# A change to a kernel

A Trainium2 kernel in Tile for eight cores. Each change is traced through the code before it is run; then its result is given, and at the end why.

## The inputs

The reference program's inputs, by name, type and shape, before any split over the cores:

~~~text
L0_attn_x: bfloat16 [8, 1024, 256]
L0_attn_W_kv_down: bfloat16 [256, 128]
L0_attn_W_k_up: bfloat16 [128, 256]
L0_attn_W_v_up: bfloat16 [128, 256]
L0_attn_W_q: bfloat16 [256, 256]
L0_attn_W_q_rope: bfloat16 [256, 32]
L0_attn_W_k_rope: bfloat16 [128, 32]
L0_attn_W_o: bfloat16 [256, 256]
L0_ffn_wqkv: bfloat16 [2, 256, 1536]
L0_ffn_q_scale: bfloat16 [2, 64]
L0_ffn_k_scale: bfloat16 [2, 64]
L0_ffn_wo: bfloat16 [2, 512, 256]
L0_ffn_ln_g: bfloat16 [2, 256]
L0_ffn_ln_b: bfloat16 [2, 256]
L0_ffn_w1: bfloat16 [2, 256, 1364]
L0_ffn_b1: bfloat16 [2, 1364]
L0_ffn_w2: bfloat16 [2, 682, 256]
L0_ffn_b2: bfloat16 [2, 256]
~~~

## The kernel

This version passes the check below.

~~~python
import math
from contextlib import ExitStack
import numpy as np
import ml_dtypes
from concourse import mybir
import concourse.bass as bass
from concourse.libnrt import logical_to_physical_core_id, get_dma_mask_from_physical, PhysicalAddress
BF = mybir.dt.bfloat16
F32 = mybir.dt.float32
I32 = mybir.dt.int32
A = mybir.ActivationFunctionType
O = mybir.AluOpType
AX = mybir.AxisListType
PSUM = bass.MemoryType.PSUM
NBLK, W, D = 8, 1024, 256
NC_ = 4
C = 256
HT = 114
HID = 682
LNS = 40
S1S = 1.0 / math.sqrt(48.0)
NEGBIG = -3.0e38
SAFE_BOUND = 60.0
LNSET = "natural_log_exp_and_others"
NOSYNC = mybir.DependencyInfo(mybir.DependencyClass.NoSync, mybir.DependencyReason.DATA)
def input_shard_spec():
    return {"L0_attn_x": (("core_a", "core_b", "hbm"), None, None)}
def _bf(a):
    return np.ascontiguousarray(a.astype(ml_dtypes.bfloat16))
CM_ID, CM_SH, CM_CA, CM_EB, CM_QE, CM_RE, CM_S4, CM_N = 0, 128, 256, 384, 512, 544, 576, 1088
def _consts():
    t = np.arange(W, dtype=np.float64)
    inv = 1.0 / 10000.0 ** (np.arange(0, 32, 2) / 32.0)
    fr = np.outer(inv, t)
    c16, s16 = np.cos(fr), np.sin(fr)
    rope = np.stack([np.concatenate([c16] * 4, 0), np.concatenate([s16] * 4, 0)], 1)
    half = np.arange(0, 64, 2, dtype=np.float64)
    inv = 1.0 / 10000.0 ** (half / 64.0)
    fr = np.outer(inv, t)
    base = (half + 0.4 * 64) / (1.4 * 64)
    sc = base[:, None] ** ((t[None, :] - W // 2) / 64.0)
    c, s = np.cos(fr), np.sin(fr)
    xp = np.stack([c * sc, s * sc, c / sc, s / sc], 1)
    xp = np.concatenate([xp] * 4, 0)
    cm = np.zeros((128, CM_N), np.float64)
    cm[:, CM_ID:CM_ID + 128] = np.eye(128)
    cm[:, CM_SH:CM_SH + 128] = np.eye(128, k=1)
    cm[127, CM_CA] = 1.0
    for p in range(128):
        cm[p, CM_EB + 32 * (p // 32):CM_EB + 32 * (p // 32) + 32] = 1.0
    for t_ in range(2):
        for p in range(128):
            cm[p, CM_QE + 16 * t_ + 8 * t_ + p // 16] = 1.0
    cm[0:32, CM_RE:CM_RE + 16] = 1.0
    cm[32:64, CM_RE + 16:CM_RE + 32] = 1.0
    for h in range(4):
        cm[h, CM_S4 + 128 * h:CM_S4 + 128 * h + 128] = 1.0
    return _bf(rope), _bf(xp), _bf(cm)
class Act:
    def __init__(self, tc, sc):
        self.tc, self.sc = tc, sc
        self.reset()
    def reset(self):
        self.head, self.seg, self.pending = None, [], False
    def rec(self, r):
        ins = r.ins
        if self.pending and self.seg:
            for i in self.seg:
                self.tc.add_manual_dep(ins, i.name, NOSYNC, reason="act order")
            self.head, self.seg, self.pending = ins, [ins], False
        else:
            self.pending = False
            if self.head is not None:
                self.tc.add_manual_dep(ins, self.head.name, NOSYNC, reason="act order")
            self.seg.append(ins)
        return r
    def fence(self):
        self.pending = True
    def act(self, *a, **k):
        return self.rec(self.sc.activation(*a, **k))
    def copy(self, *a, **k):
        return self.sc.copy(*a, **k)
def kernel(tc, ins, outs):
    nc = tc.nc
    v, g, sc, pe, sy = nc.vector, nc.gpsimd, nc.scalar, nc.tensor, nc.sync
    act = Act(tc, sc)
    out = outs[0]
    pid = nc.partition_id()
    rope_np, xp_np, cm_np = _consts()
    rope_d = nc.inline_tensor(rope_np, name="rope_tab")
    xp_d = nc.inline_tensor(xp_np, name="xpos_tab")
    cm_d = nc.inline_tensor(cm_np, name="cmat")
    es = ExitStack()
    pool = lambda name, bufs, **k: es.enter_context(tc.tile_pool(name=name, bufs=bufs, **k))
    cst = pool("cst", 1)
    psS = pool("psS", 2, space=PSUM)
    psM = pool("psM", 4, space=PSUM)
    def mm(shape=(128, 512), dt=F32, nm="mm"):
        return psM.tile(list(shape), dt, name=nm, tag="mm")
    early = tc.tile_pool(name="early", bufs=1)
    ea = early.__enter__()
    X = cst.tile([128, NBLK, D], BF, name="X")
    xr = ins["L0_attn_x"][0].rearrange("(b p) d -> p b d", p=128)
    cm = cst.tile([128, CM_N], BF, name="cm")
    wkd = ea.tile([128, 2, 128], BF, name="wkd")
    wqr = ea.tile([128, 2, 64], BF, name="wqr")
    wkr = ea.tile([128, 64], BF, name="wkr")
    wq = ea.tile([128, 2, 256], BF, name="wq")
    wku = ea.tile([128, 256], BF, name="wku")
    rope = ea.tile([64, 2, W], BF, name="rope")
    wvu = ea.tile([128, 256], BF, name="wvu")
    qsr = ea.tile([1, 4, 64], BF, name="qsr")
    xp = ea.tile([128, 4, W], BF, name="xp")
    wo0 = cst.tile([128, 2, 256], BF, name="wo_s1")
    b1r = ea.tile([1, 2, 1364], BF, name="b1r")
    b2r = ea.tile([1, 2, 256], BF, name="b2r")
    lgb = ea.tile([4, 256], BF, name="lgb")
    wst, LW = [], [{}, {}]
    wkv_r = [ins["L0_ffn_wqkv"][l].rearrange("(k p) c -> p k c", p=128) for l in range(2)]
    sc.dma_start(out=cm[:], in_=cm_d[:, :])
    sy.dma_start(out=X[:, 0:4], in_=xr[:, 0:4])
    sy.dma_start(out=X[:, 4:8], in_=xr[:, 4:8])
    sc.dma_start(out=wkd[:], in_=ins["L0_attn_W_kv_down"].rearrange("(k p) c -> p k c", p=128))
    sy.dma_start(out=wqr[:, :, 0:32], in_=ins["L0_attn_W_q_rope"].rearrange("(k p) c -> p k c", p=128))
    sy.dma_start(out=wkr[:, 0:32], in_=ins["L0_attn_W_k_rope"][:, :])
    sy.dma_start(out=wku[:], in_=ins["L0_attn_W_k_up"][:, :])
    sy.dma_start(out=wq[:], in_=ins["L0_attn_W_q"].rearrange("(k p) c -> p k c", p=128))
    sy.dma_start(out=rope[:], in_=rope_d[:, :, :])
    sy.dma_start(out=qsr[:, 0:2].rearrange("p l d -> p (l d)"), in_=ins["L0_ffn_q_scale"].rearrange("l d -> (l d)").unsqueeze(0))
    sy.dma_start(out=qsr[:, 2:4].rearrange("p l d -> p (l d)"), in_=ins["L0_ffn_k_scale"].rearrange("l d -> (l d)").unsqueeze(0))
    sy.dma_start(out=xp[:], in_=xp_d[:, :, :])
    sy.dma_start(out=wvu[:], in_=ins["L0_attn_W_v_up"][:, :])
    for l in range(2):
        wst.append(ea.tile([128, 2, 1024], BF, name=f"wst{l}"))
        sy.dma_start(out=wst[l][:], in_=wkv_r[l][:, :, 0:1024])
    sy.dma_start(out=b1r[:].rearrange("p l c -> p (l c)"), in_=ins["L0_ffn_b1"].rearrange("l c -> (l c)").unsqueeze(0))
    sy.dma_start(out=b2r[:].rearrange("p l c -> p (l c)"), in_=ins["L0_ffn_b2"].rearrange("l c -> (l c)").unsqueeze(0))
    sy.dma_start(out=lgb[0:2], in_=ins["L0_ffn_ln_g"][:, :])
    sy.dma_start(out=lgb[2:4], in_=ins["L0_ffn_ln_b"][:, :])
    sy.dma_start(out=wo0[:], in_=ins["L0_attn_W_o"].rearrange("(k p) c -> p k c", p=128))
    for l in range(2):
        d = LW[l]
        d["wv"] = cst.tile([128, 2, 512], BF, name=f"wv{l}")
        sy.dma_start(out=d["wv"][:], in_=wkv_r[l][:, :, 1024:1536])
        d["wo"] = cst.tile([128, 4, 256], BF, name=f"wo{l}")
        sy.dma_start(out=d["wo"][:], in_=ins["L0_ffn_wo"][l].rearrange("(k p) c -> p k c", p=128))
        d["w1"] = cst.tile([128, 2, 1364], BF, name=f"w1{l}")
        sy.dma_start(out=d["w1"][:], in_=ins["L0_ffn_w1"][l].rearrange("(k p) c -> p k c", p=128))
        d["w2"] = cst.tile([HT, 6, 256], BF, name=f"w2{l}")
        sy.dma_start(out=d["w2"][:, 0:5], in_=ins["L0_ffn_w2"][l, 0:5 * HT].rearrange("(k p) c -> p k c", p=HT))
        sy.dma_start(out=d["w2"][0:HID - 5 * HT, 5], in_=ins["L0_ffn_w2"][l, 5 * HT:HID])
    ident = cm[:, CM_ID:CM_ID + 128]
    warm = psS.tile([128, 2, 512], F32, name="warm", tag="S")
    for i in range(14):
        pe.matmul(warm[:, i % 2], lhsT=ident, rhs=cm[:, 0:512], start=True, stop=True)
    act.rec(sc.preload_act_table_set(LNSET))
    epst = cst.tile([128, 3], F32, name="epst")
    g.memset(epst[:, 0:1], 1e-5)
    g.memset(epst[:, 1:2], 0.5 * LNS * math.log(2.0))
    g.memset(epst[:, 2:3], 1e-35)
    ones = cst.tile([1, 256], BF, name="ones")
    g.memset(ones[:], 1.0)
    wqp = cst.tile([128, 2, 4, 128], BF, name="wqp")
    wkp = cst.tile([128, 4, 2, 128], BF, name="wkp")
    g.memset(wqp[:], 0.0)
    g.memset(wkp[:], 0.0)
    va = cst.tile([128, NBLK, 16, 17], BF, name="va")
    g.memset(va[:, :, :, 16:17], 1.0)
    v.tensor_scalar_mul(wqr[:, :, 32:48], wqr[:, :, 16:32], -1.0)
    v.tensor_copy(wqr[:, :, 48:64], wqr[:, :, 0:16])
    v.tensor_scalar_mul(wkr[:, 32:48], wkr[:, 16:32], -1.0)
    v.tensor_copy(wkr[:, 48:64], wkr[:, 0:16])
    def ln_rstd(p, mv, nb, nm):
        r = p.tile([128, nb], F32, name=f"rs{nm}", tag=f"rs{nm}")
        act.act(r[:], mv, A.Ln, bias=epst[:, 0:1])
        act.act(r[:], r[:], A.Exp, scale=-0.5)
        return r
    qsx = ea.tile([1, 4, 2, 4, 32], BF, name="qsx")
    for a in range(4):
        g.tensor_copy(qsx[:, a], qsr[:, a].rearrange("p (h d) -> p h d", h=2).unsqueeze(2).to_broadcast((1, 2, 4, 32)))
    QS = []
    for l in range(2):
        p = mm((128, 4), F32, "prep")
        for qk in range(2):
            for hf in range(2):
                pe.matmul(p[:, 2 * qk + hf:2 * qk + hf + 1],
                          lhsT=qsx[:, 2 * qk + l, hf].rearrange("p r d -> p (r d)"),
                          rhs=ones[:, 0:1], start=True, stop=True)
        qs = ea.tile([128, 8], F32, name=f"qs{l}")
        v.tensor_copy(qs[:, 0:4], p[:])
        v.tensor_scalar_mul(qs[:, 4:8], p[:], -1.0)
        QS.append(qs)
    xT = cst.tile([128, 2, W], BF, name="xT")
    ckv = cst.tile([128, W], BF, name="ckv")
    rp = cst.tile([64, W], BF, name="rp")
    mx = ea.tile([32, 2], F32, name="mx")
    mxk = ea.tile([32, 2], F32, name="mxk")
    for hf4 in range(2):
        cs = slice(512 * hf4, 512 * hf4 + 512)
        st = ea.tile([128, 4, 6], F32, name="st", tag=f"st{hf4}")
        mv = ea.tile([128, 4, 2], F32, name="mv", tag=f"mv{hf4}")
        for b in range(4):
            v.bn_stats(st[:, b], X[:, 4 * hf4 + b])
            v.bn_aggr(mv[:, b], st[:, b])
        r = ln_rstd(ea, mv[:, :, 1], 4, f"a{hf4}")
        xn = ea.tile([128, 4, D], BF, name="xn", tag=f"xn{hf4}")
        p = mm((128, 2, 512), BF, "tp")
        for b in range(4):
            v.tensor_scalar(xn[:, b], X[:, 4 * hf4 + b], mv[:, b, 0:1], r[:, b:b + 1], O.subtract, O.mult)
            for k in range(2):
                pe.transpose(p[:, k, b * 128:(b + 1) * 128], xn[:, b, k * 128:(k + 1) * 128], ident)
        v.tensor_copy(xT[:, :, cs], p[:])
        p = mm()
        for k in range(2):
            pe.matmul(p[:], lhsT=wkd[:, k], rhs=xT[:, k, cs], start=k == 0, stop=k == 1)
        act.copy(ckv[:, cs], p[:])
        rr = psS.tile([128, 2, 512], F32, name="rr", tag="S")
        for hf in range(2):
            for k in range(2):
                pe.matmul(rr[0:32, hf], lhsT=wqr[:, k, 32 * hf:32 * hf + 32], rhs=xT[:, k, cs], start=k == 0, stop=k == 1)
            pe.matmul(rr[32:64, hf], lhsT=wkr[:, 32 * hf:32 * hf + 32], rhs=ckv[:, cs], start=True, stop=True)
        t12 = ea.tile([64, 2, 512], BF, name="t12", tag=f"t12{hf4}")
        v.tensor_mul(t12[:], rr[0:64], rope[:, :, cs])
        v.tensor_add(rp[:, cs], t12[:, 0], t12[:, 1])
        sq = ea.tile([128, 5, 512], BF, name="sq", tag=f"sq{hf4}")
        g.tensor_mul(sq[0:64, 4], rp[:, cs], rp[:, cs])
        for t in range(2):
            p = mm()
            pe.matmul(p[:], lhsT=wku[:, t * 128:(t + 1) * 128], rhs=ckv[:, cs], start=True, stop=True)
            act.act(sq[:, 2 + t], p[:], A.Square)
            p = mm()
            for k in range(2):
                pe.matmul(p[:], lhsT=wq[:, k, t * 128:(t + 1) * 128], rhs=xT[:, k, cs], start=k == 0, stop=k == 1)
            act.act(sq[:, t], p[:], A.Square)
        for i, m_ in ((0, mx), (1, mxk)):
            p = mm((32, 512), F32, "ssq")
            for t in range(2):
                pe.matmul(p[0:16], lhsT=cm[:, CM_QE + 16 * t:CM_QE + 16 * t + 16], rhs=sq[:, 2 * i + t], start=t == 0, stop=False)
            pe.matmul(p[0:16], lhsT=cm[0:64, CM_RE + 16 * i:CM_RE + 16 * i + 16], rhs=sq[0:64, 4], start=False, stop=True)
            v.tensor_reduce(m_[0:16, hf4:hf4 + 1], p[0:16], AX.X, O.max)
    mxb = ea.tile([16, 2], BF, name="mxb")
    v.tensor_tensor(mxb[:, 0:1], mx[0:16, 0:1], mx[0:16, 1:2], O.max)
    v.tensor_tensor(mxb[:, 1:2], mxk[0:16, 0:1], mxk[0:16, 1:2], O.max)
    p = mm((1, 2, 16), F32, "fl")
    for i in range(2):
        pe.matmul(p[:, i], lhsT=mxb[:, i:i + 1], rhs=ident[0:16, 0:16], start=True, stop=True)
    fr = ea.tile([1, 64], F32, name="fr")
    v.tensor_copy(fr[:, 0:32], p[:].rearrange("p a b -> p (a b)"))
    v.tensor_mul(fr[:, 32:48], fr[:, 0:16], fr[:, 16:32])
    v.tensor_reduce(fr[:, 48:49], fr[:, 32:48], AX.X, O.max)
    v.tensor_scalar_mul(fr[:, 48:49], fr[:, 48:49], (S1S / SAFE_BOUND) ** 2)
    qs2 = ea.tile([1, 4, 64], F32, name="qs2")
    g.tensor_mul(qs2[:], qsr[:], qsr[:])
    v.tensor_reduce(fr[:, 49:53], qs2[:], AX.X, O.max)
    v.tensor_mul(fr[:, 53:55], fr[:, 49:51], fr[:, 51:53])
    v.tensor_scalar_mul(fr[:, 53:55], fr[:, 53:55], (8.0 / SAFE_BOUND) ** 2)
    v.tensor_reduce(fr[:, 55:56], fr[:, 53:55], AX.X, O.max)
    v.tensor_tensor(fr[:, 56:57], fr[:, 55:56], fr[:, 48:49], O.max)
    flag = cst.tile([1, 1], I32, name="flag")
    v.tensor_scalar(flag[:], fr[:, 56:57], 1.0, None, O.is_gt)
    for b in range(0, NBLK, 2):
        p = mm((128, 2, 256))
        for i in range(2):
            pe.matmul(p[:, i], lhsT=ckv[:, (b + i) * 128:(b + i + 1) * 128], rhs=wvu[:], start=True, stop=True)
        v.tensor_copy(va[:, b:b + 2, :, 0:16], p[:].rearrange("p b (h d) -> p b h d", d=16))
    for e in range(2):
        for k in range(2):
            v.tensor_copy(wqp[:, k, :, 64 * e:64 * e + 32], wq[:, k].rearrange("p (t e d) -> p e t d", e=2, d=32)[:, e])
        for m in range(2):
            v.tensor_copy(wkp[:, :, m, 64 * e + 16 * m:64 * e + 16 * m + 16],
                          wku[:].rearrange("p (t e m d) -> p e m t d", e=2, m=2, d=16)[:, e, m])
    for l in range(2):
        d = LW[l]
        d["wp"] = cst.tile([128, 2, 2, 2, 2, 128], BF, name=f"wp{l}")
        for k in range(2):
            for qk in range(2):
                for gr in range(2):
                    c0 = qk * 512 + gr * 256
                    v.tensor_copy(d["wp"][:, k, qk, gr].rearrange("p a (h x) -> p a h x", x=32),
                                  wst[l][:, k, c0:c0 + 256].rearrange("p (h a x) -> p a h x", a=2, x=32))
        qs = QS[l]
        tab = cst.tile([128, 2, 2, 2, W], BF, name=f"tab{l}")
        for qk in range(2):
            for hf in range(2):
                v.tensor_scalar_mul(tab[:, qk, 0, hf], xp[:, 2 * qk], qs[:, 2 * qk + hf:2 * qk + hf + 1])
                c_ = 2 * qk + hf + (4 if hf else 0)
                v.tensor_scalar_mul(tab[:, qk, 1, hf], xp[:, 2 * qk + 1], qs[:, c_:c_ + 1])
        d["tab"] = tab
        p = mm((128, 12), F32, "prep")
        b1 = cst.tile([128, 12], F32, name=f"b1{l}")
        for m in range(12):
            c0 = (m // 6) * HID + (m % 6) * HT
            sz = HT if m % 6 < 5 else HID - 5 * HT
            pe.matmul(p[0:sz, m:m + 1], lhsT=b1r[:, l, c0:c0 + sz], rhs=ones[:, 0:1], start=True, stop=True)
        for m0 in (0, 6):
            z = HID - 5 * HT
            v.tensor_copy(b1[0:HT, m0:m0 + 5], p[0:HT, m0:m0 + 5])
            v.tensor_copy(b1[0:z, m0 + 5:m0 + 6], p[0:z, m0 + 5:m0 + 6])
        d["b1"] = b1
    p = mm((128, 2, 4), BF, "prep")
    for k in range(2):
        pe.transpose(p[:, k], lgb[:, k * 128:(k + 1) * 128], ident[0:4, 0:4])
    gb = cst.tile([128, 2, 4], F32, name="gb")
    v.tensor_copy(gb[:], p[:])
    p = mm((128, 2, 256), F32, "prep")
    pe.matmul(p[:].rearrange("p a b -> p (a b)"), lhsT=ones[:, 0:128], rhs=b2r[:].rearrange("p l c -> p (l c)"), start=True, stop=True)
    b2b = cst.tile([128, 2, 256], BF, name="b2b")
    act.copy(b2b[:], p[:])
    early.__exit__(None, None, None)
    ka = cst.tile([128, 4, 2, W], BF, name="ka")
    Y = cst.tile([128, NBLK, D], BF, name="Y")
    X1 = X
    wk = pool("wk", 1, reuse_waits="tile")
    w2p = pool("w2p", 2, reuse_waits="tile")
    w3p = pool("w3p", 4, reuse_waits="tile")
    pp1 = pool("pp1", 8, reuse_waits="tile")
    pp2 = pool("pp2", 4, reuse_waits="tile")
    land = nc.dram_tensor("land", [2, 8, 128, 4 * D], BF)
    CH = [{}, {}]
    safe = [False]
    QA = {}
    def s1q(c):
        cs = slice(C * c, C * c + C)
        qa = w2p.tile([128, 4, C], BF, name="qa", tag="qa")
        QA[c] = qa
        for t0 in (0, 2):
            p = mm((128, 2, C), F32, "pq")
            for i in range(2):
                for k in range(2):
                    pe.matmul(p[:, i], lhsT=wqp[:, k, t0 + i], rhs=xT[:, k, cs], start=k == 0, stop=k == 1)
            act.copy(qa[:, t0:t0 + 2], p[:])
            yield
        for t0 in range(4):
            p = mm((128, 2, C), F32, "pk")
            for i in range(2):
                pe.matmul(p[:, i], lhsT=wkp[:, t0, i], rhs=ckv[:, cs], start=True, stop=True)
            if t0 % 2:
                act.copy(ka[:, t0, :, cs], p[:])
            else:
                v.tensor_copy(ka[:, t0, :, cs], p[:])
            yield
        for e in range(2):
            sy.dma_start(out=qa[64 * e + 32:64 * e + 64], in_=rp[0:32, cs].unsqueeze(1).to_broadcast((32, 4, C)))
            sy.dma_start(out=ka[64 * e + 32:64 * e + 64].rearrange("p t m n -> p (t m) n")[:, :, cs],
                         in_=rp[32:64, cs].unsqueeze(1).to_broadcast((32, 8, C)))
        yield
    def neg_rows(M):
        nm = w2p.tile([128, 2, 4], BF, name="nm", tag="nm")
        v.tensor_scalar_mul(nm[:], M[:], -1.0)
        p = mm((4, 2, 128), BF, "nt")
        for qb in range(2):
            pe.transpose(p[:, qb], nm[:, qb], ident)
        NM = wk.tile([128, C], BF, name="NM", tag="NM")
        v.memset(NM[:], 0.0)
        v.tensor_copy(NM[0:4], p[:].rearrange("p a b -> p (a b)"))
        return NM
    def s1_max(c, T):
        M = w2p.tile([128, 2, 4], F32, name="M1", tag="M1")
        for qb in range(2):
            n = (2 * c + qb + 1) * 128
            for e in range(2):
                for m in range(2):
                    s = psS.tile([128, 1024], F32, name="sm", tag="S")
                    for o0 in range(0, n, 512):
                        w_ = min(512, n - o0)
                        pe.matmul(s[:, o0:o0 + w_], lhsT=QA[c][64 * e:64 * e + 64, T, qb * 128:qb * 128 + 128],
                                  rhs=ka[64 * e:64 * e + 64, T, m, o0:o0 + w_], start=True, stop=True)
                    t_ = pp1.tile([128, 1024], BF, name="smt", tag="pt")
                    act.copy(t_[:, 0:n], s[:, 0:n])
                    g.affine_select(out=t_[:, n - 128:n], in_=t_[:, n - 128:n], pattern=[[-1, 128]], compare_op=O.is_ge,
                                    fill=NEGBIG, base=0, channel_multiplier=1)
                    v.tensor_reduce(M[:, qb, 2 * e + m:2 * e + m + 1], t_[:, 0:n], AX.X, O.max)
        return neg_rows(M)
    def loc_max(gr, qT, kT, prev):
        M = w2p.tile([128, 2, 4], F32, name="M1", tag="M1")
        for qb in range(2):
            js = [(kT, qb, 1)]
            if qb == 1:
                js.insert(0, (kT, 0, 0))
            elif prev:
                js.insert(0, (prev[0], 1, 0))
            n = 128 * len(js)
            for h in range(4):
                r0 = 32 * h
                s = psS.tile([128, 1024], F32, name="sm", tag="S")
                for i, (kt, kb, _) in enumerate(js):
                    for hf in range(2):
                        pe.matmul(s[:, 128 * i:128 * i + 128], lhsT=qT[r0:r0 + 32, gr, hf, qb * 128:qb * 128 + 128],
                                  rhs=kt[r0:r0 + 32, gr, hf, kb * 128:kb * 128 + 128], start=hf == 0, stop=hf == 1,
                                  tile_position=(r0, 0))
                t_ = pp1.tile([128, 1024], BF, name="smt", tag="pt")
                act.copy(t_[:, 0:n], s[:, 0:n])
                for i, (_, _, cur) in enumerate(js):
                    sg = -1 if cur else 1
                    ap = t_[:, 128 * i:128 * i + 128]
                    g.affine_select(out=ap, in_=ap, pattern=[[sg, 128]], compare_op=O.is_ge, fill=NEGBIG, base=0,
                                    channel_multiplier=-sg)
                v.tensor_reduce(M[:, qb, h:h + 1], t_[:, 0:n], AX.X, O.max)
        return neg_rows(M)
    def s4(h):
        return cm[:, CM_S4 + 128 * h:CM_S4 + 128 * h + 128]
    def s1(c):
        qa = QA[c]
        ob = wk.tile([128, 2, 256], BF, name="ob", tag="ob")
        def scores(T, m, NM):
            P = []
            for t in range(c, -1, -1):
                s = psS.tile([128, 2, 512], F32, name="s1", tag="S")
                pt = pp1.tile([128, 2, 512], BF, name="pt", tag="pt")
                for i in range(2):
                    kb = 2 * t + i
                    q0 = 128 if (t == c and i == 1) else 0
                    for e in range(2):
                        pe.matmul(s[:, e, 256 * i:256 * i + C - q0], lhsT=ka[64 * e:64 * e + 64, T, m, kb * 128:(kb + 1) * 128],
                                  rhs=qa[64 * e:64 * e + 64, T, q0:C], start=True, stop=NM is None)
                        if NM is not None:
                            pe.matmul(s[:, e, 256 * i:256 * i + C - q0], lhsT=s4(2 * e + m), rhs=NM[:, q0:C], start=False, stop=True)
                n = 512 if t < c else 384
                act.act(pt[:, :, 0:n], s[:, :, 0:n], A.Exp, scale=S1S)
                if t == c:
                    ap = pt[:].rearrange("p e (i n) -> p e i n", n=256)[:, :, :, 0:128]
                    g.affine_select(out=ap, in_=ap, pattern=[[0, 2], [0, 2], [1, 128]],
                                    compare_op=O.is_ge, fill=0.0, base=0, channel_multiplier=-1)
                P.insert(0, pt)
                yield
            return P
        def pv(T, m, P):
            o = mm((128, 2, 2, 17), F32, "o1")
            for qb in range(2):
                nk = 2 * c + qb + 1
                order = list(range(nk)) if c else list(range(nk - 1, -1, -1))
                for e in range(2):
                    for n_, kb in enumerate(order):
                        col = 256 * (kb % 2) + (128 * qb if kb < 2 * c + 1 else 0)
                        pe.matmul(o[:, qb, e], lhsT=P[kb // 2][:, e, col:col + 128],
                                  rhs=va[:, kb, 4 * T + 2 * e + m], start=n_ == 0, stop=n_ == nk - 1)
            rc = w2p.tile([128, 2, 2], F32, name="rc", tag="rc")
            v.reciprocal(rc[:], o[:, :, :, 16])
            v.tensor_mul(ob[:, :, 64 * T:64 * T + 64].rearrange("p b (e m d) -> p b e m d", e=2, d=16)[:, :, :, m], o[:, :, :, 0:16],
                         rc[:].unsqueeze(3).to_broadcast((128, 2, 2, 16)))
        todo = None
        for T in range(4):
            NM = s1_max(c, T) if safe[0] else None
            for m in range(2):
                P = yield from scores(T, m, NM)
                if todo:
                    pv(*todo)
                todo = (T, m, P)
                yield
        pv(*todo)
        yield
        p = mm((128, 2, C), BF, "tp")
        for b in range(2):
            for k in range(2):
                pe.transpose(p[:, k, b * 128:(b + 1) * 128], ob[:, b, k * 128:(k + 1) * 128], ident)
        oT = wk.tile([128, 2, C], BF, name="oT1", tag="oT1")
        v.tensor_copy(oT[:], p[:])
        p = mm((128, 2, 256))
        for b in range(2):
            for k in range(2):
                pe.matmul(p[:, b], lhsT=oT[:, k, b * 128:(b + 1) * 128], rhs=wo0[:, k], start=k == 0, stop=k == 1)
        b0 = 2 * c
        v.tensor_add(X1[:, b0:b0 + 2], p[:], X[:, b0:b0 + 2])
        st = w2p.tile([128, 2, 6], F32, name="st1", tag="st1")
        mv = w2p.tile([128, 2, 2], F32, name="mv1", tag="mv1")
        for b in range(2):
            v.bn_stats(st[:, b], X1[:, b0 + b])
            v.bn_aggr(mv[:, b], st[:, b])
        r = ln_rstd(w2p, mv[:, :, 1], 2, "b")
        for b in range(2):
            v.tensor_scalar(Y[:, b0 + b], X1[:, b0 + b], mv[:, b, 0:1], r[:, b:b + 1], O.subtract, O.mult)
        yield
    def attn(l, c):
        d = LW[l]
        cs = slice(C * c, C * c + C)
        b0 = 2 * c
        xs = w2p.tile([128, 2 * C + 1], BF, name="xs", tag=f"xs{l}")
        if c == 0:
            g.memset(xs[:, C:C + 1], 0.0)
        else:
            g.tensor_copy(xs[:, C:C + 1], CH[l]["xs"][:, 2 * C:2 * C + 1])
        CH[l]["xs"] = xs
        p = mm((128, 2, C), BF, "tp")
        for b in range(2):
            for k in range(2):
                pe.transpose(p[:, k, b * 128:(b + 1) * 128], Y[:, b0 + b, k * 128:(k + 1) * 128], ident)
        act.copy(xs[:, 0:C], p[:, 0])
        act.copy(xs[:, C + 1:2 * C + 1], p[:, 1])
        hT = [xs[:, 0:C], xs[:, C:2 * C]]
        raw = w2p.tile([128, 2, 2, 2, C], BF, name="raw", tag="raw")
        rb = w2p.tile([128, 2, 2, C], BF, name="rb", tag="rb")
        sqs = []
        for qk in range(2):
            for gr in range(2):
                p = mm((128, 2, C), F32, "pr")
                for hf in range(2):
                    for k in range(2):
                        pe.matmul(p[:, hf], lhsT=d["wp"][:, k, qk, gr, hf], rhs=hT[k], start=k == 0, stop=k == 1)
                if gr == 0:
                    act.copy(raw[:, qk, gr], p[:])
                else:
                    v.tensor_copy(raw[:, qk, gr], p[:])
                sq = w3p.tile([128, 2, C], BF, name="sq", tag="sq")
                g.tensor_mul(sq[:], raw[:, qk, gr], raw[:, qk, gr])
                sqs.append(sq)
                yield
        yield "proj"
        for qk in range(2):
            ss = mm((128, 2, C), F32, "ss")
            for gr in (1, 0):
                for hf in range(2):
                    pe.matmul(ss[:, gr], lhsT=cm[:, CM_EB:CM_EB + 128], rhs=sqs[2 * qk + gr][:, hf], start=hf == 0, stop=hf == 1)
            lnt = wk.tile([128, 2, C], F32, name="lnt", tag="lnt")
            act.act(lnt[:], ss[:], A.Ln, scale=float(2.0 ** LNS), bias=epst[:, 2:3])
            act.act(rb[:, qk], lnt[:], A.Exp, scale=-0.5, bias=epst[:, 1:2])
            v.tensor_scalar_min(rb[:, qk], rb[:, qk], 1e12)
            yield
        vt = w2p.tile([128, 2, 8, 65], BF, name="vt", tag=f"vt{l}")
        g.memset(vt[:, :, :, 64:65], 1.0)
        for b in range(2):
            p = mm()
            for k in range(2):
                pe.matmul(p[:], lhsT=hT[k][:, b * 128:(b + 1) * 128], rhs=d["wv"][:, k], start=k == 0, stop=k == 1)
            act.copy(vt[:, b, :, 0:64], p[:].rearrange("p (h d) -> p h d", d=64))
        yield
        qT = w2p.tile([128, 2, 2, C], BF, name="qT", tag="qT")
        kT = w2p.tile([128, 2, 2, C], BF, name="kT", tag=f"kT{l}")
        for qk, dst in ((0, qT), (1, kT)):
            rw = raw[:, qk]
            v.tensor_mul(rw, rw, rb[:, qk].unsqueeze(2).to_broadcast((128, 2, 2, C)))
            aa = wk.tile([128, 2, 2, C], BF, name="aa", tag="aa")
            T = d["tab"][:, qk]
            v.tensor_mul(aa[:], rw, T[:, 0, :, cs].unsqueeze(1).to_broadcast((128, 2, 2, C)))
            v.tensor_mul(rw, rw, T[:, 1, :, cs].unsqueeze(1).to_broadcast((128, 2, 2, C)))
            for hf in range(2):
                v.tensor_add(dst[:, :, hf], aa[:, :, hf], rw[:, :, 1 - hf])
            yield
        prev = CH[l].get("prev")
        CH[l]["prev"] = (kT, vt)
        on = wk.tile([128, 2, 512], BF, name="on", tag=f"on{l}")
        PT = []
        for gr in range(2):
            pts = []
            PT.append(pts)
            S = [psS.tile([128, 2, 512], F32, name="s2", tag="S") for _ in range(2)]
            jobs = [(kT, 0, 128, 0, 256), (kT, 128, 384, 128, 128)]
            if prev:
                jobs.insert(0, (prev[0], 128, 0, 0, 128))
            NM = loc_max(gr, qT, kT, prev) if safe[0] else None
            for kt, k0, o0, q0, n in jobs:
                for hf in range(2):
                    for pe_ in range(4):
                        r0 = 32 * pe_
                        lm = pe.matmul(S[pe_ // 2][:, pe_ % 2, o0:o0 + n], lhsT=kt[r0:r0 + 32, gr, hf, k0:k0 + 128],
                                  rhs=qT[r0:r0 + 32, gr, hf, q0:q0 + n], start=hf == 0, stop=hf == 1 and NM is None,
                                  tile_position=(r0, 0))
                if NM is not None:
                    for h in range(4):
                        lm = pe.matmul(S[h // 2][:, h % 2, o0:o0 + n], lhsT=s4(h), rhs=NM[:, q0:q0 + n], start=False, stop=True)
            for pr in range(2):
                s = S[pr]
                pt = pp2.tile([128, 2, 512], BF, name="pt2", tag="pt2")
                z = 0 if prev else 128
                act.act(pt[:, :, z:512], s[:, :, z:512], A.Exp, scale=8.0)
                pv = pt[:].rearrange("p e (i s n) -> p e i s n", s=2, n=128)
                ap = pv[:, :, :, 1]
                g.affine_select(out=ap, in_=ap, pattern=[[0, 2], [0, 2], [1, 128]], compare_op=O.is_ge, fill=0.0,
                                base=0, channel_multiplier=-1)
                if prev:
                    ap = pv[:, :, :, 0]
                    g.affine_select(out=ap, in_=ap, pattern=[[0, 2], [0, 2], [-1, 128]], compare_op=O.is_ge, fill=0.0,
                                    base=0, channel_multiplier=1)
                else:
                    ap = pv[:, :, 1, 0]
                    g.affine_select(out=ap, in_=ap, pattern=[[0, 2], [-1, 128]], compare_op=O.is_ge, fill=0.0,
                                    base=0, channel_multiplier=1)
                pts.append(pt)
            yield
        for gr in range(2):
            pts = PT[gr]
            for qb in range(2):
                o = mm((128, 4, 65), F32, "o2")
                for h in range(4):
                    pt = pts[h // 2][:, h % 2]
                    js = [(256 * qb + 128, vt[:, qb])]
                    if qb == 1:
                        js.insert(0, (256, vt[:, 0]))
                    elif prev:
                        js.insert(0, (0, prev[1][:, 1]))
                    for n_, (o0, vv) in enumerate(js):
                        om = pe.matmul(o[:, h], lhsT=pt[:, o0:o0 + 128], rhs=vv[:, 4 * gr + h], start=n_ == 0, stop=n_ == len(js) - 1)
                        if gr == 0 and qb == 0 and h == 0 and n_ == 0:
                            tc.add_manual_dep(om.ins, lm.ins.name, NOSYNC, reason="pe order")
                rc = w2p.tile([128, 4], F32, name="rc2", tag="rc2")
                v.reciprocal(rc[:], o[:, :, 64])
                v.tensor_mul(on[:, qb, 256 * gr:256 * gr + 256].rearrange("p (h d) -> p h d", d=64), o[:, :, 0:64],
                             rc[:].unsqueeze(2).to_broadcast((128, 4, 64)))
            yield
        oT = wk.tile([128, 4, C], BF, name="oT2", tag="oT2")
        p = mm((128, 4, C), BF, "tp")
        for b in range(2):
            for k in range(4):
                pe.transpose(p[:, k, b * 128:(b + 1) * 128], on[:, b, k * 128:(k + 1) * 128], ident)
        v.tensor_copy(oT[:], p[:])
        p = mm((128, 2, 256))
        for b in range(2):
            for k in range(4):
                pe.matmul(p[:, b], lhsT=oT[:, k, b * 128:(b + 1) * 128], rhs=d["wo"][:, k], start=k == 0, stop=k == 3)
        v.tensor_add(Y[:, b0:b0 + 2], p[:], Y[:, b0:b0 + 2])
        yield
        sh = mm((128, 2, 128), F32, "sh")
        for b in range(2):
            if b == 1:
                pb = Y[:, b0, 128:256]
            else:
                pb = CH[l].get("last")
            pe.matmul(sh[:, b], lhsT=cm[:, CM_SH:CM_SH + 128], rhs=Y[:, b0 + b, 128:256], start=True, stop=pb is None)
            if pb is not None:
                pe.matmul(sh[:, b], lhsT=cm[:, CM_CA:CM_CA + 128], rhs=pb, start=False, stop=True)
        if c < NC_ - 1:
            last = w2p.tile([128, 128], BF, name="last", tag=f"last{l}")
            g.tensor_copy(last[:], Y[:, b0 + 1, 128:256])
            CH[l]["last"] = last[:]
        st = w2p.tile([128, 2, 2, 6], F32, name="stf", tag="stf")
        mv = w2p.tile([128, 2, 2], F32, name="mvf", tag="mvf")
        for b in range(2):
            v.bn_stats(st[:, b, 0], Y[:, b0 + b, 0:128])
            v.bn_stats(st[:, b, 1], sh[:, b])
            v.bn_aggr(mv[:, b], st[:, b].rearrange("p a s -> p (a s)"))
        r = ln_rstd(w2p, mv[:, :, 1], 2, "f")
        xn = w2p.tile([128, 2, D], BF, name="xn2", tag="xn2")
        for b in range(2):
            v.tensor_scalar(xn[:, b, 0:128], Y[:, b0 + b, 0:128], mv[:, b, 0:1], r[:, b:b + 1], O.subtract, O.mult)
            v.tensor_scalar(xn[:, b, 128:256], sh[:, b], mv[:, b, 0:1], r[:, b:b + 1], O.subtract, O.mult)
        hT2 = w2p.tile([128, 2, C], BF, name="hT2", tag=f"hT2{l}")
        p = mm((128, 2, C), BF, "tp")
        for b in range(2):
            for k in range(2):
                pe.transpose(p[:, k, b * 128:(b + 1) * 128], xn[:, b, k * 128:(k + 1) * 128], ident)
        for k in range(2):
            v.tensor_scalar(hT2[:, k], p[:, k], gb[:, k, l:l + 1], gb[:, k, 2 + l:3 + l], O.mult, O.add)
        CH[l]["hT"] = hT2
        res = wk.tile([128, 2, 256], BF, name="res", tag=f"res{l}")
        g.tensor_add(res[:], Y[:, b0:b0 + 2], b2b[:, l].unsqueeze(1).to_broadcast((128, 2, 256)))
        if l == 1:
            g.tensor_add(res[:], res[:], X1[:, b0:b0 + 2])
        CH[l]["res"] = res[:]
        yield
    def ffn1(l, c):
        d = LW[l]
        hT2 = CH[l]["hT"]
        u = w2p.tile([128, 6, C], BF, name="u", tag=f"u")
        for m in range(6):
            sz = HT if m < 5 else HID - 5 * HT
            p = mm((128, 2, C), F32, "pf")
            for ag in (1, 0):
                c0 = ag * HID + m * HT
                for k in range(2):
                    pe.matmul(p[0:sz, ag], lhsT=d["w1"][:, k, c0:c0 + sz], rhs=hT2[:, k], start=k == 0, stop=k == 1)
            gl = w2p.tile([128, C], BF, name="gl", tag="gl")
            act.act(gl[0:sz], p[0:sz, 1], A.Gelu, bias=d["b1"][0:sz, 6 + m:7 + m])
            v.scalar_tensor_tensor(u[0:sz, m], p[0:sz, 0], d["b1"][0:sz, m:m + 1], gl[0:sz], O.add, O.mult)
            yield
        CH[l]["u"] = u
    def ffn2(l, c):
        d = LW[l]
        b0 = 2 * c
        u = CH[l]["u"]
        p = mm((128, 2, 256))
        for b in range(2):
            for m in range(6):
                sz = HT if m < 5 else HID - 5 * HT
                pe.matmul(p[:, b], lhsT=u[0:sz, m, b * 128:(b + 1) * 128], rhs=d["w2"][0:sz, m], start=m == 0, stop=m == 5)
        v.tensor_add((Y if l == 0 else X1)[:, b0:b0 + 2], p[:], CH[l]["res"])
        yield
    def run(*gens):
        gens = [x for x in gens if x is not None]
        while gens:
            for x in list(gens):
                if next(x, "end") == "end":
                    gens.remove(x)
    def w(gen, k=1):
        while True:
            for _ in range(k):
                if next(gen, "end") == "end":
                    return
            yield
    def gelus(*gens):
        act.fence()
        run(*gens)
        act.fence()
        act.rec(sc.preload_act_table_set(LNSET))
    def until(gen, mark):
        while True:
            x = next(gen, "end")
            if x in (mark, "end"):
                return
            yield
    def take(gen, n):
        for _ in range(n):
            if next(gen, "end") == "end":
                return
            yield
    def send(cc, ci):
        for arm in tc.SwitchCoreId([mybir.EngineType.Pool]):
            r = arm.logical % 8
            me = logical_to_physical_core_id(arm.logical, arm.node_id_4)
            if r == 0:
                if ci == 0:
                    cc.wait_entry_barrier(synchronizes=[land[:, :, :, :]])
            else:
                dst = logical_to_physical_core_id(arm.logical - r, arm.node_id_4)
                pa = PhysicalAddress.from_phys(dst, node_id=arm.node_id_4)
                cc.remote_dma(land[ci, r], X1[:, 4 * ci:4 * ci + 4].rearrange("p b d -> p (b d)"), remote_sem=cc.sems[ci],
                              pid=pa.pnc, routing_id=pa.rid, dma_engine_mask=get_dma_mask_from_physical(me, dst))
    def recv(cc):
        for arm in tc.SwitchCoreId([mybir.EngineType.Pool]):
            r = arm.logical % 8
            me = logical_to_physical_core_id(arm.logical, arm.node_id_4)
            if r == 0:
                for ci in range(2):
                    tot = sum(bin(get_dma_mask_from_physical(logical_to_physical_core_id(arm.logical + q, arm.node_id_4), me)).count("1")
                              for q in range(1, 8))
                    cc.wait_inc(cc.sems[ci], tot, acquire=[land[ci]])
    with es:
        cc = es.enter_context(tc.collective(replica_groups=[list(range(8))], shared_outs=[land[:, :, :, :]], sems=2))
        unsafe = nc.values_load(flag[0:1, 0:1], min_val=0, max_val=1)
        with tc.If(unsafe > 0) as cond:
            act.reset()
            act.rec(sc.preload_act_table_set(LNSET))
            safe[0] = True
            for c in range(NC_):
                run(s1q(c))
                run(s1(c))
            for l in range(2):
                for c in range(NC_):
                    run(attn(l, c))
                    gelus(ffn1(l, c))
                    run(ffn2(l, c))
            send(cc, 0)
            send(cc, 1)
        with cond.Else():
            act.reset()
            act.rec(sc.preload_act_table_set(LNSET))
            safe[0] = False
            CH[0].clear()
            CH[1].clear()
            run(s1q(0))
            run(s1(0), s1q(1))
            A0, A1 = attn(0, 0), None
            run(A0, w(s1(1), 2), s1q(2))
            for t in range(NC_ + 1):
                n0 = attn(0, t + 1) if t + 1 < NC_ else None
                act.fence()
                run(ffn1(0, t) if t < NC_ else None, ffn1(1, t - 1) if t > 0 else None, until(n0, "proj") if n0 else None)
                act.fence()
                act.rec(sc.preload_act_table_set(LNSET))
                run(ffn2(1, t - 1) if t > 0 else None, ffn2(0, t) if t < NC_ else None, n0, attn(1, t) if t < NC_ else None,
                    w(s1(t + 2), t + 3) if t + 2 < NC_ else None, s1q(t + 3) if t + 3 < NC_ else None)
                if t == 2:
                    send(cc, 0)
            send(cc, 1)
        act.reset()
        recv(cc)
        with tc.If(pid == 0):
            for ci in range(2):
                for r in range(8):
                    src = X1[:, 4 * ci:4 * ci + 4] if r == 0 else land[ci, r].rearrange("p (b d) -> p b d", d=D)
                    (sy if r % 2 else sc).dma_start(out=out[r, ci * 512:ci * 512 + 512].rearrange("(b p) d -> p b d", p=128), in_=src)
~~~

## The check

Each version is built for the chip and then run in the instruction-level simulator with its race detector on. The run must end, and the outputs must be finite and agree with the reference within bounds. A version can fail by a data race, a semaphore race, a deadlock, NaN or inf, wrong values, a read of memory that it has not written, or a refusal by the build. The simulator fills memory that was never written with NaN and refuses most reads of bytes that still belong to an earlier tile. Tile gives a tile its slot at its first write; tiles of one tag take their slots in the order in which the code first writes them, while other ready work may be reordered; a deadlock over slots is found when the kernel is built.

## Change 1, to the kernel above

~~~diff
--- before.py
+++ after.py
@@ -27,7 +27,7 @@
     return {"L0_attn_x": (("core_a", "core_b", "hbm"), None, None)}
 def _bf(a):
     return np.ascontiguousarray(a.astype(ml_dtypes.bfloat16))
-CM_ID, CM_SH, CM_CA, CM_EB, CM_QE, CM_RE, CM_S4, CM_N = 0, 128, 256, 384, 512, 544, 576, 1088
+CM_ID, CM_SH, CM_CA, CM_EB, CM_QE, CM_RE, CM_S4, CM_N = 0, 128, 256, 384, 512, 544, 576, 704
 def _consts():
     t = np.arange(W, dtype=np.float64)
     inv = 1.0 / 10000.0 ** (np.arange(0, 32, 2) / 32.0)
@@ -53,8 +53,7 @@
             cm[p, CM_QE + 16 * t_ + 8 * t_ + p // 16] = 1.0
     cm[0:32, CM_RE:CM_RE + 16] = 1.0
     cm[32:64, CM_RE + 16:CM_RE + 32] = 1.0
-    for h in range(4):
-        cm[h, CM_S4 + 128 * h:CM_S4 + 128 * h + 128] = 1.0
+    cm[0, CM_S4:CM_S4 + 128] = 1.0
     return _bf(rope), _bf(xp), _bf(cm)
 class Act:
     def __init__(self, tc, sc):
@@ -312,7 +311,7 @@
     X1 = X
     wk = pool("wk", 1, reuse_waits="tile")
     w2p = pool("w2p", 2, reuse_waits="tile")
-    w3p = pool("w3p", 4, reuse_waits="tile")
+    w3p = pool("w3p", 3, reuse_waits="tile")
     pp1 = pool("pp1", 8, reuse_waits="tile")
     pp2 = pool("pp2", 4, reuse_waits="tile")
     land = nc.dram_tensor("land", [2, 8, 128, 4 * D], BF)
@@ -347,12 +346,13 @@
     def neg_rows(M):
         nm = w2p.tile([128, 2, 4], BF, name="nm", tag="nm")
         v.tensor_scalar_mul(nm[:], M[:], -1.0)
-        p = mm((4, 2, 128), BF, "nt")
-        for qb in range(2):
-            pe.transpose(p[:, qb], nm[:, qb], ident)
-        NM = wk.tile([128, C], BF, name="NM", tag="NM")
+        NM = wk.tile([128, 4, C], BF, name="NM", tag="lnt")
         v.memset(NM[:], 0.0)
-        v.tensor_copy(NM[0:4], p[:].rearrange("p a b -> p (a b)"))
+        for h in range(4):
+            p = mm((1, 2, 128), BF, "nt")
+            for qb in range(2):
+                pe.transpose(p[:, qb], nm[:, qb, h:h + 1], ident)
+            v.tensor_copy(NM[0:1, h], p[:].rearrange("p a b -> p (a b)"))
         return NM
     def s1_max(c, T):
         M = w2p.tile([128, 2, 4], F32, name="M1", tag="M1")
@@ -397,8 +397,7 @@
                                     channel_multiplier=-sg)
                 v.tensor_reduce(M[:, qb, h:h + 1], t_[:, 0:n], AX.X, O.max)
         return neg_rows(M)
-    def s4(h):
-        return cm[:, CM_S4 + 128 * h:CM_S4 + 128 * h + 128]
+    s4 = cm[:, CM_S4:CM_S4 + 128]
     def s1(c):
         qa = QA[c]
         ob = wk.tile([128, 2, 256], BF, name="ob", tag="ob")
@@ -414,7 +413,7 @@
                         pe.matmul(s[:, e, 256 * i:256 * i + C - q0], lhsT=ka[64 * e:64 * e + 64, T, m, kb * 128:(kb + 1) * 128],
                                   rhs=qa[64 * e:64 * e + 64, T, q0:C], start=True, stop=NM is None)
                         if NM is not None:
-                            pe.matmul(s[:, e, 256 * i:256 * i + C - q0], lhsT=s4(2 * e + m), rhs=NM[:, q0:C], start=False, stop=True)
+                            pe.matmul(s[:, e, 256 * i:256 * i + C - q0], lhsT=s4, rhs=NM[:, 2 * e + m, q0:C], start=False, stop=True)
                 n = 512 if t < c else 384
                 act.act(pt[:, :, 0:n], s[:, :, 0:n], A.Exp, scale=S1S)
                 if t == c:
@@ -556,7 +555,7 @@
                                   tile_position=(r0, 0))
                 if NM is not None:
                     for h in range(4):
-                        lm = pe.matmul(S[h // 2][:, h % 2, o0:o0 + n], lhsT=s4(h), rhs=NM[:, q0:q0 + n], start=False, stop=True)
+                        lm = pe.matmul(S[h // 2][:, h % 2, o0:o0 + n], lhsT=s4, rhs=NM[:, h, q0:q0 + n], start=False, stop=True)
             for pr in range(2):
                 s = S[pr]
                 pt = pp2.tile([128, 2, 512], BF, name="pt2", tag="pt2")
@@ -639,16 +638,16 @@
                 pe.transpose(p[:, k, b * 128:(b + 1) * 128], xn[:, b, k * 128:(k + 1) * 128], ident)
         for k in range(2):
             v.tensor_scalar(hT2[:, k], p[:, k], gb[:, k, l:l + 1], gb[:, k, 2 + l:3 + l], O.mult, O.add)
-        CH[l]["hT"] = hT2
-        res = wk.tile([128, 2, 256], BF, name="res", tag=f"res{l}")
+        CH[l]["hT", c] = hT2
+        res = w2p.tile([128, 2, 256], BF, name="res", tag=f"res{l}")
         g.tensor_add(res[:], Y[:, b0:b0 + 2], b2b[:, l].unsqueeze(1).to_broadcast((128, 2, 256)))
         if l == 1:
             g.tensor_add(res[:], res[:], X1[:, b0:b0 + 2])
-        CH[l]["res"] = res[:]
+        CH[l]["res", c] = res[:]
         yield
     def ffn1(l, c):
         d = LW[l]
-        hT2 = CH[l]["hT"]
+        hT2 = CH[l]["hT", c]
         u = w2p.tile([128, 6, C], BF, name="u", tag=f"u")
         for m in range(6):
             sz = HT if m < 5 else HID - 5 * HT
@@ -661,17 +660,17 @@
             act.act(gl[0:sz], p[0:sz, 1], A.Gelu, bias=d["b1"][0:sz, 6 + m:7 + m])
             v.scalar_tensor_tensor(u[0:sz, m], p[0:sz, 0], d["b1"][0:sz, m:m + 1], gl[0:sz], O.add, O.mult)
             yield
-        CH[l]["u"] = u
+        CH[l]["u", c] = u
     def ffn2(l, c):
         d = LW[l]
         b0 = 2 * c
-        u = CH[l]["u"]
+        u = CH[l]["u", c]
         p = mm((128, 2, 256))
         for b in range(2):
             for m in range(6):
                 sz = HT if m < 5 else HID - 5 * HT
                 pe.matmul(p[:, b], lhsT=u[0:sz, m, b * 128:(b + 1) * 128], rhs=d["w2"][0:sz, m], start=m == 0, stop=m == 5)
-        v.tensor_add((Y if l == 0 else X1)[:, b0:b0 + 2], p[:], CH[l]["res"])
+        v.tensor_add((Y if l == 0 else X1)[:, b0:b0 + 2], p[:], CH[l]["res", c])
         yield
     def run(*gens):
         gens = [x for x in gens if x is not None]
@@ -685,6 +684,16 @@
                 if next(gen, "end") == "end":
                     return
             yield
+    def par(*gens):
+        gens = list(gens)
+        while gens:
+            for x in list(gens):
+                if next(x, "end") == "end":
+                    gens.remove(x)
+            yield
+    def chain(*gens):
+        for x in gens:
+            yield from x
     def gelus(*gens):
         act.fence()
         run(*gens)
@@ -747,18 +756,40 @@
             CH[1].clear()
             run(s1q(0))
             run(s1(0), s1q(1))
-            A0, A1 = attn(0, 0), None
-            run(A0, w(s1(1), 2), s1q(2))
-            for t in range(NC_ + 1):
-                n0 = attn(0, t + 1) if t + 1 < NC_ else None
+            def group(gen):
                 act.fence()
-                run(ffn1(0, t) if t < NC_ else None, ffn1(1, t - 1) if t > 0 else None, until(n0, "proj") if n0 else None)
+                run(gen)
                 act.fence()
                 act.rec(sc.preload_act_table_set(LNSET))
-                run(ffn2(1, t - 1) if t > 0 else None, ffn2(0, t) if t < NC_ else None, n0, attn(1, t) if t < NC_ else None,
-                    w(s1(t + 2), t + 3) if t + 2 < NC_ else None, s1q(t + 3) if t + 3 < NC_ else None)
-                if t == 2:
-                    send(cc, 0)
+            run(w(s1(1), 2), attn(0, 0), s1q(2))
+            run(attn(0, 1), w(s1(2), 2), s1q(3))
+            p02, p10 = attn(0, 2), attn(1, 0)
+            def g1():
+                yield from par(ffn1(0, 0), until(p02, "proj"))
+                yield from ffn2(0, 0)
+                yield from par(ffn1(0, 1), until(p10, "proj"))
+                yield from ffn2(0, 1)
+            group(g1())
+            run(w(s1(3), 2), chain(p10, attn(1, 1)), chain(p02, attn(0, 3)))
+            p12 = attn(1, 2)
+            def g2():
+                yield from par(ffn1(0, 2))
+                yield from ffn2(0, 2)
+                yield from par(ffn1(0, 3), until(p12, "proj"))
+                yield from ffn2(0, 3)
+                yield from par(ffn1(1, 0))
+                yield from ffn2(1, 0)
+                yield from par(ffn1(1, 1))
+                yield from ffn2(1, 1)
+            group(g2())
+            send(cc, 0)
+            run(p12, attn(1, 3))
+            def g3():
+                yield from ffn1(1, 2)
+                yield from ffn2(1, 2)
+                yield from ffn1(1, 3)
+                yield from ffn2(1, 3)
+            group(g3())
             send(cc, 1)
         act.reset()
         recv(cc)
~~~

### Trace

Step 1. Hunks in order.
- `CM_N` 1088 to 704; the four selector blocks become one block with row 0 set (`cm`, columns 576 to 703).
- `w3p` goes from 4 to 3 buffers; its only tag is `"sq"`.
- `neg_rows`: NM becomes `[128, 4, C]` under tag `"lnt"` of `wk`; four one-row `mm` tiles per call.
- `s4` becomes a slice; both correction matmuls index `NM[:, h, ...]`.
- `res` moves from `wk` to `w2p`; `CH` keys for hT, res and u gain `c`.
- New helpers `par` and `chain`.
- The Else schedule is rewritten into runs and three Gelu groups, with `p02`, `p10` and `p12` advanced early to "proj"; `send(cc, 0)` moves after `group(g2())`.

Step 2. Constants. Does any user of `cm` read past column 704? The warm matmul reads 0:512, `CM_RE + 32` ends at 608 inside `CM_S4`. `CM_RE` is 544, so its two blocks are 544:560 and 560:576. The figure 608 was wrong: the end is 576, exactly where `CM_S4` begins. The selector ends at 704. In bounds.

Step 3. Selector algebra. Previously row h of NM was picked by block h. Now `lhsT=s4` has ones only in row 0, and `NM[0:1, h]` holds the negated maxima for h. The product over K = 128 is row 0 broadcast to 128 outputs, with rows 1 to 127 of NM zeroed by `v.memset(NM[:], 0.0)`. Index `2 * e + m` agrees with the column written in `s1_max`. The transpose of `nm[:, qb, h:h + 1]` (128 by 1) gives 1 by 128 at partition 0, and each `p[:, qb]` is an even, aligned run of bf16. The values match the old ones.

Step 4. Tag `"lnt"`, one slot. NM is 4 * 256 * 2 = 2048 bytes, and lnt is 2 * 256 * 4 = 2048 bytes. In the unsafe arm, `lnt` is written and read before `loc_max` in the same attn, and NM for gr = 0 is last read by matmuls coded before NM for gr = 1. In `s1`, NM for T is last read in the scores for m = 1, before `s1_max(c, T + 1)`. No cycle there. The `mm` tiles in `neg_rows` are each drained by a copy at once.

Step 5. Space. cm loses 768 bytes per partition, w3p 1024, the NM tag 512; `res` gains 2 * 512. The total shrinks, so no sum is needed.

Step 6. `"sq"` with three slots in a single attn. The code writes sq0 to sq3 (order qk, gr), then ss for qk = 0 reads sq1 and sq0. Must sq3 wait? Yes, until sq0 or sq1 is released by the matmuls of `ss` for qk = 0. Does that ss need sq3? No: it reads `sqs[0]` and `sqs[1]` and needs an `mm` slot after pr3, whose tile is drained into `raw` independently of sq3. Other ready work may be reordered, so ss for qk = 0 goes ahead of sq3. An attn that nothing else overlaps survives three slots, which covers the unsafe arm.

Step 7. The first Else runs. `run(w(s1(1), 2), attn(0, 0), s1q(2))` and `run(attn(0, 1), w(s1(2), 2), s1q(3))` each hold one attn. The `qa` tag has two slots: qa2 waits for s1(0), coded in the previous run; qa3 waits for s1(1), likewise. Y for blocks 2 and 3 is written by s1(1), exhausted before `attn(0, 1)` begins. Y blocks 4 and 5 come from s1(2), ended before `p02` starts. Nothing stuck so far.

Step 8. Group g1, by hand. `par(ffn1(0, 0), until(p02, "proj"))`: ffn1 gives six yields; `until` advances p02 through its four projection yields and stops at "proj". By then p02 has coded four sq writes; call them a0, a1, a2, a3. No ss of p02 has been coded. After `ffn2(0, 0)`, `par(ffn1(0, 1), until(p10, "proj"))` codes four more in attn(1, 0): b0, b1, b2, b3. Order of first writes on the tag: a0 a1 a2 a3 b0 b1 b2 b3, on three slots. `raw` and `rb` have two slots and two owners, so those fit.

Step 9. Who releases the a tiles? Only p02's own ss matmuls: a0 and a1 by its ss for qk = 0, a2 and a3 by qk = 1. Those are coded in `run(w(s1(3), 2), chain(p10, attn(1, 1)), chain(p02, attn(0, 3)))`. In the first round, `w` moves s1(3) two steps, then `chain(p10, ...)` resumes p10 past "proj" and codes its `ss = mm((128, 2, C), F32, "ss")` for qk = 0; only then does `chain(p02, ...)` code p02's ss for qk = 0. Both are tag `"mm"` of `psM`, and p10's tile comes first.

Step 10. Can p02's ss be written ahead of p10's ss? Tiles of one tag take their slots at first write in code order, so p02's ss tile must follow p10's ss tile. The four `mm` slots do not alter that order. The first matmul into p10's ss is for gr = 1: it reads `sqs[1]` of p10, which is b1. b1 follows a3 and b0 on the sq tag.
- a3 needs one of a0, a1, a2 to be released.
- a0 and a1 need p02's ss for qk = 0; a2 needs its ss for qk = 1.
- p02's ss needs p10's ss to be first written.
- p10's ss needs b1, which needs a3.
The chain closes on itself. Reordering of ready work gives no way out, since each link is either a data dependence or a slot order.

Step 11. Would four slots have changed it? a3 would fit, but b0 and b1 would still wait for a releases behind p10's ss. So the cycle comes from the interleaving of p02 and p10, and the cut in `w3p` only tightens it. In the earlier schedule only one attn was parked at "proj", and it was listed before `attn(1, t)` in the run.

Step 12. Remaining places. The new `CH` keys: `"hT", c` and `"res", c` are set in attn's final segment before the matching ffn1 and ffn2; `"u", c` at ffn1's end, before ffn2. hT2 and res have two slots per layer with at most two owners waiting. `u` shares two slots, and each is consumed by the following ffn2. `send(cc, 0)` follows ffn2(1, 0) and ffn2(1, 1), which finish X1 blocks 0 to 3. `p12` is alone at "proj" in g2 and resumes before attn(1, 3), so it has no such crossing.

Step 13. Weighing. The values, bounds and space look sound; the single fault is the slot cycle between `"sq"` and `"mm"` in the Else arm. Both arms are built whichever runs, so the cycle holds on every schedule and should be met at the build. The forecast is a deadlock over slots.

Verdict before the run: it deadlocks (chance of passing: 5 in 100).

### Result

The version deadlocked.

~~~text
concourse.bass_interp.DeadlockException: Deadlock detected!
Tile vt_13488 (needed by I-13489, InstMemset from kernel.py::518) is waiting for a slot of tag 'vt1' of pool 'w2p' (bufs=2); all of that tag's slots are held by vt_11266, vt_12146.
Tile vt_12156 (needed by I-12157, InstMemset from kernel.py::518) is waiting for a slot of tag 'vt0' of pool 'w2p' (bufs=2); all of that tag's slots are held by vt_10509, vt_11276.
Tile sq_11053 (needed by I-11054, InstTensorTensor from kernel.py::503) is waiting for a slot of tag 'sq' (without tag= or offset=, a tile's tag is its name) of pool 'w3p' (bufs=3); all of that tag's slots are held by sq_11005, sq_11021, sq_11037.
Tile pt_11370 (needed by I-11375, InstActivation from kernel.py::79) is waiting for a slot of tag 'pt' (without tag= or offset=, a tile's tag is its name) of pool 'pp1' (bufs=8); all of that tag's slots are held by pt_11194, pt_11202, pt_11227, pt_11234, pt_11259, pt_11287, pt_11294, pt_11317.
If the tiles on a line above must be live at the same time, raise bufs= for their tag or give some of them another tag.
Core 0, ins I-11112, InstTensorTensor from kernel.py::503 deadlocked waiting for instruction I-11054, InstTensorTensor from kernel.py::503 to start in instruction I-11112
Core 0, ins I-11128, InstTensorTensor from kernel.py::503 deadlocked waiting for instruction I-11112, InstTensorTensor from kernel.py::503 to start in instruction I-11128
Core 0, ins I-11209, InstMatmult from kernel.py::511 deadlocked waiting for instruction I-11128, InstTensorTensor from kernel.py::503 to complete in instruction I-11209
Core 0, ins I-11210, InstMatmult from kernel.py::511 deadlocked waiting for instruction I-11128, InstTensorTensor from kernel.py::503 to complete in instruction I-11210
Core 0, ins I-11210, InstMatmult from kernel.py::511 deadlocked waiting for instruction I-11209, InstMatmult from kernel.py::511 to start in instruction I-11210
[cut]
~~~

## Trying a fix

Step 10 found it: `sq_11053` (a3) waits on `sq_11005`, `sq_11021`, `sq_11037`; I-11112 and I-11128 are b0 and b1, and I-11209 is p10's `ss` matmul. One repair is p02's `ss` coded first and four slots; with three, b1 still waits for p02's second `ss`.

~~~diff
--- before.py
+++ after.py
@@ -312,5 +312,5 @@
     wk = pool("wk", 1, reuse_waits="tile")
     w2p = pool("w2p", 2, reuse_waits="tile")
-    w3p = pool("w3p", 3, reuse_waits="tile")
+    w3p = pool("w3p", 4, reuse_waits="tile")
     pp1 = pool("pp1", 8, reuse_waits="tile")
     pp2 = pool("pp2", 4, reuse_waits="tile")
@@ -771,5 +771,5 @@
                 yield from ffn2(0, 1)
             group(g1())
-            run(w(s1(3), 2), chain(p10, attn(1, 1)), chain(p02, attn(0, 3)))
+            run(w(s1(3), 4), chain(p02, attn(0, 3)), chain(p10, attn(1, 1)))
             p12 = attn(1, 2)
             def g2():
~~~

p02's first `ss` frees a0 and a1 for b0 and b1, which p10's needs. A hidden fault is mended too: `attn(0, 3)` begins in round 12, but `s1(3)` writes Y blocks 6 and 7 in step 42, round 21 at two steps a round; at four it is round 11. The fourth buffer returns 1024 bytes, leaving 256 below the original. The remaining risk is the lockstep use of four `pt2` slots, which counts as free of a cycle. Chance of passing: 82 in 100.

The patched version was refused by the build.

~~~text
ValueError: Not enough space for pool "pp2" with 8 kb per partition, max_allocated=0 in MemoryType.SB. There was 7.75 kb per partition left
Pool allocated at kernel.py:93
~~~

### A second try, on top of the first

The run did not reach the slots: the first patch fell short on space, so its cause stays untested. `pp2` needs 4 × 2048 bytes, 8 kb; 7.75 kb is left, so 256 bytes are missing. Step 5 and the first forecast counted `res` once; it has two tags, `res0` and `res1`, each gaining 1024 bytes. Against the kernel above the sum is 2048 - 768 - 512, or 768 bytes more, with `w3p` at four. A repair has to free 256 bytes and keep four `sq` slots. `last` holds 256 bytes in two buffers for each of two tags. Its only reader, the `CM_CA` matmul of the next chunk, is coded before the next copy into that tag, so one buffer serves. Moving it to `wk` frees 512.

~~~diff
--- before.py
+++ after.py
@@ -618,5 +618,5 @@
                 pe.matmul(sh[:, b], lhsT=cm[:, CM_CA:CM_CA + 128], rhs=pb, start=False, stop=True)
         if c < NC_ - 1:
-            last = w2p.tile([128, 128], BF, name="last", tag=f"last{l}")
+            last = wk.tile([128, 128], BF, name="last", tag=f"last{l}")
             g.tensor_copy(last[:], Y[:, b0 + 1, 128:256])
             CH[l]["last"] = last[:]
~~~

With 512 bytes freed, 8.25 kb is left for the 8 kb of `pp2`. The single `last` slot adds only a wait of the copy for an earlier coded matmul, which closes no cycle. What stays open is the schedule, now met for the first time: `sq` on four slots with p02's `ss` first, `pt2` shared in lockstep, and `s1(3)` at four steps a round. Each counts as sound by code order, but none has been run. Chance of passing: 80 in 100.

The patched version passed the check.

The pass confirms the patches together: the slots close no cycle and the space suffices. It tests neither the order, the fourth `"sq"` slot nor `s1(3)` at four steps alone, and the version was not run on a chip. That a repair needs four `"sq"` slots, as both tries take it, holds only while p02 and p10 resume in lockstep: by trace, coding both `ss` of p02 before p10 resumes would also open this cycle with three. No run tested that. The patch cures the fault and keeps both attns parked. It gives up the cut of `w3p`, one buffer per `last` tag, and the overlap of `s1(3)` with rounds 12 to 21.

## Why change 1 failed

The deciding rule is Tile's: slots of one tag are given at first write in code order. The message shows the queue on `"sq"`; that p02's `ss` stood behind p10's on `"mm"` follows from the rule and the listed order. Before the change one parked attn, `n0`, was listed before `attn(1, t)`, with four slots.

The second fault, by trace, falls under another rule: a read depends only on writes coded before it. The kernel above finished each s1 a run before the attn that reads its Y blocks.

On a chip. The build stops while the instructions are being ordered, so no program exists and nothing reaches a chip.

On a chip. The build stops while the instructions are being ordered, so no program exists and nothing reaches a chip.

The trace in hindsight. The cause was reached correctly; steps 8 to 10 decided it.

Step 13 is false: "the single fault is the slot cycle". `attn(0, 3)` starts in round 12 of its run, after p02's 11 remaining yields, while at two steps a round s1(3) writes Y blocks 6 and 7 in round 21. So the transposes in `attn(0, 3)` that read those blocks come first in code (by trace; no run showed it alone). The patched version has the write in round 11.

Step 5 is false: "`res` gains 2 * 512". Each slot is 1024 bytes and two tags gain one each, 2048. With `w3p` at three the net is still 256 bytes less than in the kernel above. With four it is 768 more, which the build refused in the first try until `last` moved.

To carry over. When a schedule parks several generators midway, list the first writes of every shared tag in code order, and check that the consumer freeing the earliest slots is not queued behind a tile that needs them. Also count rounds before a chained generator starts against the rounds its producer needs, and multiply each buffer by the number of its tags before calling the space sound.
